# A change to a kernel

A Trainium2 kernel in raw Bass. Each change is traced through the code before it is run; then its result is given, and at the end why.

## The inputs

From the reference program:

~~~python
kernel_name = 'mk_xattn_ffn_d4_seqx_r8_915dc6'
~~~

The reference program's inputs, by name, type and shape:

~~~text
x: float32 [16, 128, 256]
ctx_2048: float32 [16, 128, 256]
mask_Bx1x2048_fk1: float32 [16, 1, 256]
L0_xattn_encoding: float32 [2, 1, 1, 256, 8]
L0_xattn_Wq: float32 [128, 128]
L0_xattn_bq: float32 [128]
L0_xattn_Wk: float32 [128, 128]
L0_xattn_bk: float32 [128]
L0_xattn_Wv: float32 [128, 128]
L0_xattn_bv: float32 [128]
L0_xattn_Wm: float32 [128, 128]
L0_xattn_bm: float32 [128]
L0_ffn_gate_w: float32 [32, 256]
L0_ffn_w1: float32 [32, 256, 176]
L0_ffn_w2: float32 [32, 176, 256]
L0_ffn_w3: float32 [32, 256, 176]
L0_ffn_sw1: float32 [256, 352]
L0_ffn_sw2: float32 [352, 256]
L0_ffn_sw3: float32 [256, 352]
L1_xattn_ln_w: float32 [256]
L1_xattn_ln_b: float32 [256]
L1_xattn_wq: float32 [2048, 256]
L1_xattn_wq_scale: float32 []
L1_xattn_q_in_scale: float32 [256]
L1_xattn_wqx: float32 [2048, 256]
L1_xattn_wqx_scale: float32 []
L1_xattn_qx_in_scale: float32 [256]
L1_xattn_wk: float32 [1024, 256]
L1_xattn_wk_scale: float32 []
L1_xattn_k_in_scale: float32 [256]
L1_xattn_wv: float32 [1024, 256]
L1_xattn_wv_scale: float32 []
L1_xattn_v_in_scale: float32 [256]
L1_xattn_w_kv_x: float32 [2048, 256]
L1_xattn_qln_w: float32 [128]
L1_xattn_qln_b: float32 [128]
L1_xattn_kln_w: float32 [128]
L1_xattn_kln_b: float32 [128]
L1_xattn_qxln_w: float32 [128]
L1_xattn_qxln_b: float32 [128]
L1_xattn_kxln_w: float32 [128]
L1_xattn_kxln_b: float32 [128]
L1_xattn_wproj: float32 [256, 4096]
L1_xattn_proj_w_scale: float32 []
L1_xattn_proj_in_scale: float32 []
L1_xattn_proj_smooth: float32 [4096]
L1_ffn_Wr: float32 [256, 8]
L1_ffn_Wg: float32 [8, 256, 256]
L1_ffn_Wu: float32 [8, 256, 256]
L1_ffn_Wd: float32 [8, 256, 256]
L2_ffn_w_gate: float32 [1024, 256]
L2_ffn_w_up: float32 [1024, 256]
L2_ffn_w_down: float32 [256, 1024]
L2_ffn_ln_weight: float32 [1024]
L3_xattn_Wq: float32 [128, 128]
L3_xattn_bq: float32 [128]
L3_xattn_Wk: float32 [128, 128]
L3_xattn_bk: float32 [128]
L3_xattn_Wv: float32 [128, 128]
L3_xattn_bv: float32 [128]
L3_ffn_w1: float32 [682, 256]
L3_ffn_w3: float32 [682, 256]
L3_ffn_w2: float32 [256, 682]
~~~

## The kernel

This version passes the check below. Parts that the changes do not touch are left out, as marked.

~~~python
from contextlib import ExitStack
import numpy as np
import concourse.bass as bass
from concourse import mybir
F32 = mybir.dt.float32
BF16 = mybir.dt.bfloat16
U16 = mybir.dt.uint16
U32 = mybir.dt.uint32
ALU = mybir.AluOpType
ACT = mybir.ActivationFunctionType
AX = mybir.AxisListType
P = 128
# ... lines 13 to 20 left out
N_EXP, TOP_K, CAP, INTER = 32, 6, 256, 176
SLOTS = N_EXP * CAP
# ... lines 23 to 30 left out
        self.sem, self.base, self.unit = sem, base, unit
    def at(self, n):
        return self.base + n * self.unit
class Signals:
# ... lines 35 to 40 left out
        sem = self.ctx.enter_context(self.nc.semaphore(name))
        self.ends[sem] = 0
        return sem
    def claim(self, name, n, unit=1, own=False):
        if own:
            sem = self.new(name)
        else:
            words = name.split("_")
            kind = words[1] if words[1] in ("d", "p", "v", "a", "g") else words[0]
            pool, at = self.shared.setdefault(kind, []), self.taken.get(kind, 0)
# ... lines 51 to 59 left out
        self.engine, self.sem, self.n = engine, sem, 0
    def mark(self, instruction):
        instruction.then_inc(self.sem, 1)
        self.n += 1
        return self.n
    def after(self, n=None):
# ... lines 66 to 70 left out
        self.bank = [ctx.enter_context(nc.psum_tensor(f"bank{i}", [P, BANK], F32)) for i in range(8)]
# ... lines 72 to 86 left out
        sem = lambda n: self.sig.claim(n, 0, own=True).sem
        self.dve = Chain(nc.vector, sem("dve_order"))
# ... lines 89 to 142 left out
def constants():
# ... lines 144 to 158 left out
    c["c_expert"] = np.tile(np.arange(N_EXP, dtype=np.float32), (P, 1))
    c["c_slot0"] = np.tile(np.arange(N_EXP, dtype=np.float32) * CAP - 1.0, (P, 1))
# ... lines 161 to 163 left out
class TernaryWeights:
    PIECE = 768
    def __init__(self, k, names, width, count, least):
        self.k, self.names, self.width, self.count, self.least = k, names, width, count, least
# ... lines 168 to 194 left out
    def means(self, v, ps):
        return v.tensor_scalar(self.m[:, :], ps[:, 0:3], 1.0 / self.count, self.least, ALU.mult, ALU.max)
# ... lines 197 to 216 left out
class Attention(Stage):
# ... lines 218 to 235 left out
    def starts(self, t, after):
        b, rest = divmod(t - after + self.LEAD, self.heads)
        return b if rest == 0 and 0 <= b < B else None
    def ended(self, t, after):
        b, rest = divmod(t - after + 1, self.heads)
        return b - 1 if rest == 0 and 0 < b <= B else None
    def eighth(self, t, after):
        g, rest = divmod(t - after + 1, 8)
        return g - 1 if rest == 0 and 0 < g <= self.NH // 8 else None
    def quad(self, t):
        q, rest = divmod(t - self.VALUES + 1, 4)
# ... lines 247 to 332 left out
    def loads(self, b):
        i, J = b % self.NST, self.J
        loads = []
        for w, stack in enumerate((self.stack_q, self.stack_k)):
            rows = self.cut[b, w].rearrange("(s j d) c n -> j (d c) s n", j=J, d=self.hd)
            for j in range(J):
                row = 64 * j + self.ROWS
                loads.append((stack[64 * j:row, i, :, :], rows[j]))
                if self.layer == 3:
                    loads.append((stack[row:row + self.MROWS, i, :, :],
                                  self.m_out[b, w].unsqueeze(1).to_broadcast([self.MROWS, self.NS, D])))
        return loads
    def rows(self, h, more=0):
        j = h % self.J
        return slice(64 * j, 64 * j + self.ROWS + self.MROWS + more), h % self.heads // self.J
# ... lines 348 to 390 left out
    def rows_of_ones(self, sp):
        sp.wait_ge(self.v_one.sem, self.v_one.at(1))
        for i in range(self.NST):
            for j in range(self.J):
                row = 64 * j + self.ROWS + self.MROWS
                sp.dma_start(self.stack_k[row:row + self.NX, i, :, :],
                             self.one16[:, :].unsqueeze(1).to_broadcast([self.NX, self.NS, D])).then_inc(self.d_one.sem, 16)
# ... lines 398 to 406 left out
    def store_cut(self, sp, b):
# ... lines 408 to 411 left out
        sp.dma_start(self.cut[b, 0, :, 0:3, :], q[:, 0:1, :].to_broadcast([P, 3, D])).then_inc(d.sem, 16)
        sp.dma_start(self.cut[b, 1, :, 0:3, :], kk[:, :, :]).then_inc(d.sem, 16)
        sp.dma_start(self.cut[b, 0, :, 3:5, :], q[:, 1:2, :].to_broadcast([P, 2, D])).then_inc(d.sem, 16)
# ... lines 415 to 439 left out
    def load_O(self, sp, b):
# ... lines 441 to 445 left out
        sp.dma_start(self.den[:, i, :], self.r_out[b].unsqueeze(1).to_broadcast([self.heads, self.hd, D])).then_inc(self.d_or[i].sem, 16)
# ... lines 447 to 490 left out
    def values(self, t, q):
        b, first = divmod(4 * q, self.heads)
# ... lines 493 to 599 left out
    def maximum(self, v, h):
        g, at = divmod(h, 8)
# ... lines 602 to 611 left out
        at = self.starts(t, 0)
# ... lines 613 to 622 left out
        at = self.starts(t, 4)
# ... lines 624 to 632 left out
        for w, what, after in ((1, "C", 7), (0, "X", 10)):
# ... lines 634 to 642 left out
        at = self.starts(t, 9)
# ... lines 644 to 650 left out
        at = self.ended(t, self.VALUES + 14)
# ... lines 652 to 661 left out
        at = self.ended(t, self.SUM)
# ... lines 663 to 671 left out
        at = self.ended(t, self.SUM + 3)
# ... lines 673 to 711 left out
    def store_maxima(self, a, g):
        b, first = divmod(8 * g, self.heads)
# ... lines 714 to 805 left out
class Combine:
    def __init__(self, k):
        self.k = k
    def allocate(self, ctx):
        self.slot = self.k.sb("slot", [P, B, TOP_K], U32, ctx)
        self.wts = self.k.sb("wts", [P, B, 8], F32, ctx)
    def signals(self):
        claim = self.k.sig.claim
        self.d_row = [claim(f"c_d_row{j}", B, 16, own=True) for j in range(TOP_K)]
        self.v_add = claim("c_v_add", B * TOP_K, own=True)
    def gather(self, g, rows, b, j):
        if b:
            g.wait_ge(self.v_add.sem, self.v_add.at(TOP_K * (b - 1) + j + 1))
        at = bass.IndirectOffsetOnAxis(ap=self.slot[:, b, j:j + 1], axis=0)
        g.indirect_dma_start(rows[:, j, :], None, self.k.obuf, at, bounds_check=SLOTS, oob_is_err=False).then_inc(self.d_row[j].sem, 16)
    def add(self, v, rows, b, j):
        X = self.k.X
        v.wait_ge(self.d_row[j].sem, self.d_row[j].at(b + 1))
        if j:
            v.wait_ge(self.v_add.sem, self.v_add.at(TOP_K * b + j))
        v.scalar_tensor_tensor(X[:, b, :], rows[:, j, :], self.wts[:, b, j:j + 1], X[:, b, :], ALU.mult, ALU.add).then_inc(self.v_add.sem, 1)
class Fp8Weights:
# ... lines 828 to 868 left out
    def centre_kv(self, v, c_):
# ... lines 870 to 874 left out
        c.mark(v.scalar_tensor_tensor(keys, self.wmean[:, c_, :].unsqueeze(2).to_broadcast([P, GROUPS1, HD1]), -1.0 / HD1, keys,
# ... lines 876 to 883 left out
        for at in (0, 4):
# ... lines 885 to 898 left out
    def centred(self, v, n):
# ... lines 900 to 910 left out
        v.scalar_tensor_tensor(rest, mean.unsqueeze(2).to_broadcast([P, heads, HD1]), -1.0 / HD1, x, ALU.mult,
# ... lines 912 to 927 left out
TILES = SLOTS // P
class MoeTop6(Stage):
    NG = 4
    GROUPS = B // NG
# ... lines 932 to 934 left out
    LEFT, HALF = INTER - P, P // 2
    W13 = 2 * P + HALF + INTER - P
    PLACES = (0, P), (HALF, HALF + INTER - P)
    def __init__(self, k, combine, fp8):
        self.k, self.combine, self.fp8 = k, combine, fp8
        self.ctx = ExitStack()
    def allocate(self):
        k, NG = self.k, self.NG
        s = lambda name, shape, dt=F32: k.sb(f"m_{name}", shape, dt, self.ctx)
        self.token = s("token", [P, TILES], U32)
        self.xe = s("xe", [P, self.R, 2, D])
        self.w13 = s("w13", [P, self.R, DC, self.W13])
        with ExitStack() as c:
            s = lambda name, shape, dt=F32: k.sb(f"m_{name}", shape, dt, c)
            self.xn, self.xnT = s("xn", [P, B, D]), s("xnT", [P, DC, B, P])
            self.gate = s("gate", [P, DC, N_EXP])
            self.tri, self.ones16, self.trif = s("tri", [P, P], BF16), s("ones16", [P, P], BF16), s("trif", [P, P])
            self.expert, self.slot0 = s("expert", [P, N_EXP]), s("slot0", [P, N_EXP])
            self.ex, self.total = s("ex", [P, NG, N_EXP]), s("total", [P, N_EXP])
# ... lines 954 to 960 stand in the diff
            self.keep, self.where = s("keep", [P, NG, N_EXP]), s("where", [P, NG, N_EXP])
            self.slotf = s("slotf", [P, B, TOP_K])
            self.stats, self.mv, self.rstd = s("stats", [P, B, 6]), s("mv", [P, B, 2]), s("rstd", [P, B])
            self.sw13, self.sw2 = s("sw13", [P, 2, DC, self.SI]), s("sw2", [P, 3, D])
            self.sg, self.hs = s("sg", [P, 2, BANK]), s("hs", [P, 2, 3, BANK])
        with ExitStack() as c:
            s = lambda name, shape, dt=F32: k.sb(f"m_{name}", shape, dt, c)
            self.fp8.allocate_staging(c)
            self.w2, self.xeT = s("w2", [P, self.R2, 2, D]), s("xeT", [P, 2, DC, CAP])
            self.he, self.sge, self.oe = s("he", [P, 2, 2, CAP]), s("sge", [P, 2, 2, CAP]), s("oe", [P, 2, 2, D])
        self.rows_in = k.xbuf.rearrange("(b p) d -> p b d", p=P)
        self.rows_out = k.obuf[0:SLOTS, :].rearrange("(e s p) d -> e p s d", e=N_EXP, p=P)
        self.signals()
    def signals(self):
        claim, G = self.k.sig.claim, self.GROUPS
        self.d_par = claim("d_par", 6, 16)
        self.d_sw = claim("d_weights", 3, 16)
        self.d_rows = claim("m_d_rows", G, 16)
        self.v_hot, self.p_who, self.v_who, self.v_token = claim("m_v_hot", G), claim("m_p_who", G + 1), claim("m_v_who", G), claim("m_v_token", 1)
        self.v_var, self.g_rstd, self.v_one = claim("v_var", 3), claim("g_rstd", 3), claim("m_v_one", 1)
        self.v_n, self.p_tr, self.a_T = claim("v_n", B), claim("p_tr", B // 2), claim("a_T", B // 2)
        self.p_lg, self.v_lg, self.a_ex, self.v_hit, self.p_cnt, self.v_cnt, self.v_slot = (
            claim(n, G) for n in ("p_lg", "v_lg", "m_a_ex", "m_v_hit", "m_p_cnt", "m_v_cnt", "m_v_slot"))
        self.p_ua, self.p_ub, self.a_sg, self.v_hs = (claim(n, 3 * G) for n in ("p_ua", "p_ub", "a_sg", "v_h"))
        self.p_dn, self.v_dn = claim("p_dn", 2 * G), claim("v_dn", 2 * G)
        E = N_EXP
# ... lines 987 to 995 left out
    def sp(self, sp):
# ... lines 997 to 1001 left out
        sp.dma_start(self.count[:, :], A["c_count"]).then_inc(self.d_par.sem, 16)
        sp.dma_start(self.lane[:, :], A["c_lane"]).then_inc(self.d_par.sem, 16)
# ... lines 1004 to 1006 left out
        for g in range(self.GROUPS):
# ... lines 1008 to 1013 left out
        sp.wait_ge(self.v_dn.sem, self.v_dn.at(2 * self.GROUPS))
# ... lines 1015 to 1017 left out
        self.fp8.load(sp, 1)
        for e in range(self.R, N_EXP):
            self.load_up(sp, e)
            self.load_down(sp, e)
            if e % 2 == 0 and 6 <= e <= 2 * len(self.fp8.cuts):
                self.fp8.load(sp, e // 2 - 1)
            if e == N_EXP - 8:
                self.fp8.load_kv(sp)
    def load_up(self, sp, e):
        r = e % self.R
        if e >= self.R:
            sp.wait_ge(self.p_eb.sem, self.p_eb.at(e - self.R + 1))
        sp.dma_start(self.w13[:, r, :, :], self.k.A["w13"][e]).then_inc(self.d_w13[r].sem, 16)
    def load_down(self, sp, e):
        A, r2 = self.k.A, e % self.R2
        if e >= self.R2:
            sp.wait_ge(self.p_ed.sem, self.p_ed.at(e - self.R2 + 1))
        sp.dma_start(self.w2[:, r2, 0, :], A["w2"][e, 0:P, :]).then_inc(self.d_w2[r2].sem, 16)
        sp.dma_start(self.w2[self.HALF:self.HALF + self.LEFT, r2, 1, :], A["w2"][e, P:INTER, :]).then_inc(self.d_w2[r2].sem, 16)
    def pe(self, t):
# ... lines 1038 to 1056 stand in the diff
            if e < N_EXP:
                self.expert_in(t, e)
            if 1 <= e <= N_EXP:
                self.expert_up(t, e - 1)
            if e >= 2:
                self.expert_down(t, e - 2)
    def transposes(self, t, g):
        for pair in range(2):
            n, b0, ps = 2 * g + pair, 4 * g + 2 * pair, self.k.bank[6 * pair]
            t.wait_ge(self.v_n.sem, self.v_n.at(b0 + 2))
            if n >= 2:
                t.wait_ge(self.a_T.sem, self.a_T.at(n - 1))
            for i in range(2):
                for c_ in range(DC):
# ... lines 1071 to 1077 stand in the diff
        for i in range(4):
            for c_ in range(DC):
                x = t.matmul(ps[:, i * N_EXP:(i + 1) * N_EXP], self.xnT[:, c_, 4 * g + i, :], self.gate[:, c_, :],
                             start=(c_ == 0), stop=(c_ == DC - 1))
        x.then_inc(self.p_lg.sem, 1)
    def counts(self, t, g):
        ps = self.at_bank_of_counts(g)
        t.wait_ge(self.v_hit.sem, self.v_hit.at(g + 1))
        if g == 0:
            t.wait_ge(self.v_one.sem, self.v_one.at(1))
        for i in range(self.NG):
            at = ps[:, i * N_EXP:(i + 1) * N_EXP]
            for m in range(i + 1):
                t.matmul(at, self.ones16[:, :], self.hit[:, g, m, :], start=(m == 0), stop=False)
# ... lines 1092 to 1101 stand in the diff
                         start=(i == 0), stop=(i == self.NG * TOP_K - 1))
        x.then_inc(self.p_who.sem, 1)
    def turn_tokens(self, t):
        t.wait_ge(self.v_who.sem, self.v_who.at(self.GROUPS))
        t.transpose(self.k.bank[0][:, 0:P], self.who[:, :], self.k.ident[:, :]).then_inc(self.p_who.sem, 1)
    def shared_up(self, t, g, n):
        u = 3 * g + n
        r, w = pieces(self.SI)[n]
# ... lines 1110 to 1115 stand in the diff
            x = t.matmul(pa[0:w, :], self.sw13[:, 0, c_, r:r + w], xg[:, c_, :], start=(c_ == 0), stop=(c_ == DC - 1))
        x.then_inc(self.p_ua.sem, 1)
        if u == 1:
            t.wait_ge(self.v_cnt.sem, self.v_cnt.at(1))
        if u >= 2:
            t.wait_ge(self.v_hs.sem, self.v_hs.at(u - 1))
        for c_ in range(DC):
            x = t.matmul(pb[0:w, :], self.sw13[:, 1, c_, r:r + w], xg[:, c_, :], start=(c_ == 0), stop=(c_ == DC - 1))
        x.then_inc(self.p_ub.sem, 1)
    def shared_down(self, t, g, pair):
        ps = self.k.bank[6 + pair]
        t.wait_ge(self.v_hs.sem, self.v_hs.at(3 * g + 3))
        if g:
            t.wait_ge(self.v_dn.sem, self.v_dn.at(2 * (g - 1) + pair + 1))
        for tt in range(2):
            for n, (r, w) in enumerate(pieces(self.SI)):
                x = t.matmul(ps[:, tt * D:(tt + 1) * D], self.hs[0:w, g % 2, n, (2 * pair + tt) * P:(2 * pair + tt + 1) * P],
                             self.sw2[0:w, n, :], start=(n == 0), stop=(n == 2))
        x.then_inc(self.p_dn.sem, 1)
    def expert_in(self, t, e):
# ... lines 1136 to 1138 left out
        if e < 2:
            t.wait_ge(self.v_dn.sem, self.v_dn.at(2 * self.GROUPS))
# ... lines 1141 to 1153 left out
        for ps, at, w, done in ((pa[:, 0:CAP], 0, P, None), (pa[0:self.W13 - 2 * P, CAP:2 * CAP], 2 * P, self.W13 - 2 * P, self.p_ea),
                                (pb[:, 0:CAP], P, P, self.p_eb)):
# ... lines 1156 to 1158 left out
                x.then_inc(done.sem, 1)
    def expert_down(self, t, e):
        i, r2 = e % 2, e % self.R2
        ps = self.k.bank[4 + i]
        t.wait_ge(self.v_he.sem, self.v_he.at(2 * e + 2))
        t.wait_ge(self.d_w2[r2].sem, self.d_w2[r2].at(2 * (e // self.R2 + 1)))
        if e >= 2:
            t.wait_ge(self.v_oe.sem, self.v_oe.at(e - 1))
        for s_ in range(2):
            for n, (lo, hi) in enumerate(self.PLACES):
                x = t.matmul(ps[:, s_ * D:(s_ + 1) * D], self.he[lo:hi, i, n, s_ * P:(s_ + 1) * P], self.w2[lo:hi, r2, n, :],
                             start=(n == 0), stop=(n == 1))
        x.then_inc(self.p_ed.sem, 1)
    def dve(self, v):
        k, c, X, G = self.k, self.k.dve, self.k.X, self.GROUPS
        for n in range(3):
            self.moments(v, n)
            if n:
                self.normalise(v, n - 1)
# ... lines 1178 to 1196 stand in the diff
                self.shared_add(v, g - 1, 1)
# ... lines 1198 to 1206 stand in the diff
        for e in range(N_EXP + 2):
            if 1 <= e <= N_EXP:
                self.expert_product(v, e - 1)
            if e >= 2:
                self.expert_copy(v, e - 2)
            n, odd = divmod(e - 2, 2)
            if not odd and 0 <= n - 2 < len(self.fp8.cuts):
                self.fp8.left(v, n - 2)
            if odd and 0 <= n - 3 < len(self.fp8.cuts):
                self.fp8.third(v, n - 3)
            if odd and 0 <= n < len(self.fp8.cuts):
                self.fp8.centred(v, n)
            if e in (N_EXP - 2, N_EXP):
                self.fp8.centre_kv(v, (e - N_EXP + 2) // 2)
    def moments(self, v, n):
        c = self.k.dve
        bs = self.PARTS[n]
        for b in bs:
            c.mark(v.bn_stats(self.stats[:, b, :], self.k.X[:, b, :]))
        c.after()
        for b in bs:
            c.mark(v.bn_aggr(self.mv[:, b, :], self.stats[:, b, :]))
        c.after()
        at = slice(bs[0], bs[-1] + 1)
        v.tensor_scalar(self.rstd[:, at], self.mv[:, at, 1], EPS, None, ALU.add).then_inc(self.v_var.sem, 1)
    def normalise(self, v, n):
        v.wait_ge(self.g_rstd.sem, self.g_rstd.at(n + 1))
        for b in self.PARTS[n]:
            v.tensor_scalar(self.xn[:, b, :], self.k.X[:, b, :], self.mv[:, b, 0:1], self.rstd[:, b:b + 1],
                            ALU.subtract, ALU.mult).then_inc(self.v_n.sem, 1)
    def spread(self, a, n):
        return a.unsqueeze(len(a.shape)).to_broadcast(list(a.shape) + [n])
    def weights(self, v, g):
        c, NG = self.k.dve, self.NG
# ... lines 1241 to 1247 stand in the diff
    def choose(self, v, g):
        c, NG = self.k.dve, self.NG
        bs, sl = range(NG * g, NG * (g + 1)), slice(NG * g, NG * (g + 1))
        wts, ntop, hot, e, hit = self.combine.wts, self.ntop, self.hot, self.ex[:, :, :], self.hit
        v.wait_ge(self.a_ex.sem, self.a_ex.at(g + 1))
        c.mark(v.tensor_reduce(ntop[:, sl, 1], e, AX.X, ALU.add))
        c.after()
        c.mark(v.reciprocal(ntop[:, sl, 1], ntop[:, sl, 1]))
        c.mark(v.scalar_tensor_tensor(e, e, FLT_MIN, e, ALU.is_ge, ALU.mult))
        c.after()
        c.mark(v.tensor_tensor(e, e, self.spread(ntop[:, sl, 1], N_EXP), ALU.mult))
        c.after()
        c.mark(v.scalar_tensor_tensor(e, e, FLT_MIN, e, ALU.is_ge, ALU.mult))
        c.after()
        for i, b in enumerate(bs):
            c.mark(v.max(wts[:, b, :], self.ex[:, i, :]))
        c.after()
        for i, b in enumerate(bs):
            c.mark(v.max_index(self.topi[:, b, :], wts[:, b, :], self.ex[:, i, :]))
        c.after()
        c.mark(v.tensor_copy(self.topf[:, sl, :], self.topi[:, sl, :]))
        c.after()
        every = self.expert[:, :].unsqueeze(1).unsqueeze(1).to_broadcast([P, NG, TOP_K, N_EXP])
        c.mark(v.tensor_tensor(hot[:, :, :, :], every, self.spread(self.topf[:, sl, 0:TOP_K], N_EXP), ALU.is_equal))
        c.after()
        v.tensor_reduce(hit[:, g, 1:1 + NG, :], hot[:, :, :, :].rearrange("p i k e -> p i e k"), AX.X, ALU.max).then_inc(self.v_hit.sem, 1)
        v.wait_ge(self.v_hit.sem, self.v_hit.at(g + 1))
        c.mark(v.tensor_reduce(self.total[:, :], hit[:, g, :, :].rearrange("p i e -> p e i"), AX.X, ALU.add))
        c.after()
        c.mark(v.tensor_copy(hit[:, g + 1, 0, :], self.total[:, :]))
    def slots(self, v, g):
        c, NG = self.k.dve, self.NG
        sl = slice(NG * g, NG * (g + 1))
        slot, hot = self.combine.slot, self.hot
        counts = self.at_bank_of_counts(g).rearrange("p (b e) -> p b e", b=NG)
        v.wait_ge(self.p_cnt.sem, self.p_cnt.at(g + 1))
        c.mark(v.tensor_scalar(self.keep[:, :, :], counts, float(CAP), None, ALU.is_le))
        v.scalar_tensor_tensor(self.where[:, :, :], counts, -float(SLOTS), self.slot0[:, :].unsqueeze(1).to_broadcast([P, NG, N_EXP]),
                               ALU.add, ALU.add).then_inc(self.v_cnt.sem, 1)
        v.wait_ge(self.v_cnt.sem, self.v_cnt.at(g + 1))
        c.mark(v.tensor_tensor(self.where[:, :, :], self.where[:, :, :], self.keep[:, :, :], ALU.mult))
        c.after()
        c.mark(v.tensor_tensor(hot[:, :, :, :], hot[:, :, :, :], self.where[:, :, :].unsqueeze(2).to_broadcast([P, NG, TOP_K, N_EXP]),
                               ALU.mult))
        c.after()
        c.mark(v.tensor_reduce(self.slotf[:, sl, :], hot[:, :, :, :], AX.X, ALU.add))
        c.after()
        v.tensor_scalar(slot[:, sl, :], self.slotf[:, sl, :], float(SLOTS), None, ALU.add).then_inc(self.v_slot.sem, 1)
    def places(self, v, g):
# ... lines 1297 to 1319 stand in the diff
        v.wait_ge(self.p_who.sem, self.p_who.at(g + 1))
        if g:
            v.wait_ge(self.v_who.sem, self.v_who.at(g))
            v.tensor_tensor(self.who[:, :], self.who[:, :], ps, ALU.add).then_inc(self.v_who.sem, 1)
        else:
            v.tensor_copy(self.who[:, :], ps).then_inc(self.v_who.sem, 1)
    def end_tokens(self, v):
        ps, c = self.k.bank[0], self.k.dve
        v.wait_ge(self.p_who.sem, self.p_who.at(self.GROUPS + 1))
        c.mark(v.tensor_copy(self.who[:, :], ps[:, 0:P]))
        c.after()
        v.scalar_tensor_tensor(self.token[:, :], self.who[:, TILES:2 * TILES], float(P), self.who[:, 0:TILES], ALU.mult,
                               ALU.add).then_inc(self.v_token.sem, 1)
    def shared_product(self, v, g, n):
        u, w = 3 * g + n, pieces(self.SI)[n][1]
        v.wait_ge(self.a_sg.sem, self.a_sg.at(u + 1))
        v.wait_ge(self.p_ub.sem, self.p_ub.at(u + 1))
        if g >= 2:
            v.wait_ge(self.p_dn.sem, self.p_dn.at(2 * (g - 1)))
        v.tensor_tensor(self.hs[0:w, g % 2, n, :], self.sg[0:w, u % 2, :], self.k.bank[3 + 2 * (u % 2)][0:w, :],
                        ALU.mult).then_inc(self.v_hs.sem, 1)
# ... lines 1341 to 1344 left out
                        ALU.add).then_inc(self.v_dn.sem, 1)
    def expert_product(self, v, e):
        i = e % 2
        v.wait_ge(self.p_eb.sem, self.p_eb.at(e + 1))
        if e >= 2:
            v.wait_ge(self.p_ed.sem, self.p_ed.at(e - 1))
        for n, (lo, hi) in enumerate(self.PLACES):
            v.wait_ge(self.a_se.sem, self.a_se.at(2 * e + n + 1))
            v.tensor_tensor(self.he[lo:hi, i, n, :], self.sge[lo:hi, i, n, :],
                            (self.k.bank[2 * i + 1][:, 0:CAP], self.k.bank[2 * i][lo:hi, CAP:2 * CAP])[n],
                            ALU.mult).then_inc(self.v_he.sem, 1)
    def expert_copy(self, v, e):
        i = e % 2
        v.wait_ge(self.p_ed.sem, self.p_ed.at(e + 1))
        if e >= 2:
            v.wait_ge(self.d_oe[i].sem, self.d_oe[i].at(e // 2))
        v.tensor_copy(self.oe[:, i, :, :].rearrange("p s d -> p (s d)"), self.k.bank[4 + i][:, :]).then_inc(self.v_oe.sem, 1)
    def act(self, a):
        for g in range(self.GROUPS):
# ... lines 1364 to 1374 stand in the diff
            if 1 <= e <= N_EXP:
                self.expert_silu(a, e - 1)
            if e >= 3:
                self.store(a, e - 3)
            n, odd = divmod(e - 2, 2)
            if odd and 0 <= n - 2 < len(self.fp8.cuts):
                self.fp8.second(a, n - 2)
            if not odd and 0 <= n - 1 < len(self.fp8.cuts):
                self.fp8.first(a, n - 1)
            if not odd and 0 <= n < len(self.fp8.cuts):
                self.fp8.scaled(a, n)
        for i in range(2):
            a.wait_ge(self.d_oe[i].sem, self.d_oe[i].at(N_EXP // 2))
    def copy_T(self, a, g):
        for pair in range(2):
            n, b0 = 2 * g + pair, 4 * g + 2 * pair
            a.wait_ge(self.p_tr.sem, self.p_tr.at(n + 1))
            a.copy(self.xnT[:, :, b0:b0 + 2, :], self.k.bank[6 * pair][:, :].rearrange("p (c b t) -> p c b t", c=DC, b=2)).then_inc(self.a_T.sem, 1)
    def exp(self, a, g):
        a.wait_ge(self.v_lg.sem, self.v_lg.at(g + 1))
        a.activation(self.ex[:, :, :], self.ex[:, :, :], ACT.Exp).then_inc(self.a_ex.sem, 1)
    def shared_silu(self, a, g, n):
        u, w = 3 * g + n, pieces(self.SI)[n][1]
        a.wait_ge(self.p_ua.sem, self.p_ua.at(u + 1))
        if u >= 2:
            a.wait_ge(self.v_hs.sem, self.v_hs.at(u - 1))
        a.activation(self.sg[0:w, u % 2, :], self.k.bank[2 + 2 * (u % 2)][0:w, :], ACT.Silu).then_inc(self.a_sg.sem, 1)
# ... lines 1402 to 1418 left out
    def pool(self, g):
# ... lines 1420 to 1425 left out
        g.wait_ge(self.d_rows.sem, self.d_rows.at(self.GROUPS))
        for e in range(N_EXP):
# ... lines 1428 to 1434 left out
class MoeTop2(Stage):
    NE, HC, LIMIT, NG = 8, 2, 7.0, 4
    GROUPS = B // NG
    REGION = B * P
    NT = (2 * REGION + NE * (P - 1)) // P
# ... lines 1440 to 1446 left out
    def allocate(self):
        NE, NG, HC, NT = self.NE, self.NG, self.HC, self.NT
        s = lambda name, shape, dt=F32: self.k.sb(f"n_{name}", shape, dt, self.ctx)
        self.xn, self.xnT = s("xn", [P, B, D]), s("xnT", [P, 2, DC, NG, P])
        self.wr, self.expert, self.tile = s("wr", [P, DC, NE]), s("expert", [P, N_EXP]), s("tile", [P, 2, NT])
# ... lines 1452 to 1456 left out
        self.hit, self.before = s("hit", [P, B, NE], BF16), s("before", [P, B + 1, NE], BF16)
        self.where, self.region = s("where", [P, B, NE]), s("region", [P, 2, NE])
        self.slotf, self.slot, self.place = s("slotf", [P, B, 2]), s("slot", [P, B, 2], U32), s("place", [P, B, 2], U32)
# ... lines 1460 to 1469 left out
    def signals(self):
        claim, G, NT = self.k.sig.claim, self.GROUPS, self.NT
# ... lines 1472 to 1476 left out
        self.v_one, self.v_var, self.g_rstd, self.v_n = claim("n_v_one", 1), claim("v_var", G), claim("g_rstd", G), claim("v_n", G)
        self.p_tr, self.a_T = claim("p_tr", 2 * G), claim("a_T", 2 * G)
        self.p_lg, self.v_lg, self.v_df, self.a_df, self.v_hit, self.p_cnt, self.v_cnt, self.v_slot = (
            claim(n, G) for n in ("p_lg", "v_lg", "n_v_df", "n_a_df", "n_v_hit", "n_p_cnt", "n_v_cnt", "n_v_slot"))
# ... lines 1481 to 1485 left out
    def clear(self, sp):
        k, n = self.k, 8
        rows = self.rows_in.rearrange("(e p n r) d -> e p n (r d)", e=self.NE, p=P, n=n)
        for e in range(self.NE):
            sp.dma_start(rows[e], k.zero[:, :].unsqueeze(1).to_broadcast([P, n, FILL])).then_inc(self.d_clear.sem, 16)
# ... lines 1491 to 1505 left out
    def pe(self, t):
        t.wait_ge(self.d_par.sem, self.d_par.at(4))
        for g in range(self.GROUPS + 2):
            if g < self.GROUPS:
                self.transposes(t, g)
            if 1 <= g <= self.GROUPS:
                self.logits(t, g - 1)
            if g >= 2:
                self.counts(t, g - 2)
# ... lines 1515 to 1527 left out
    def transposes(self, t, g):
        t.wait_ge(self.v_n.sem, self.v_n.at(g + 1))
        for pair in range(2):
            n, b0, ps = 2 * g + pair, 4 * g + 2 * pair, self.k.bank[pair]
            if g:
                t.wait_ge(self.a_T.sem, self.a_T.at(n - 1))
# ... lines 1534 to 1537 left out
    def logits(self, t, g):
        ps = self.k.bank[2 + g % 2]
        t.wait_ge(self.a_T.sem, self.a_T.at(2 * g + 2))
        if g >= 2:
            t.wait_ge(self.v_lg.sem, self.v_lg.at(g - 1))
# ... lines 1543 to 1546 left out
        x.then_inc(self.p_lg.sem, 1)
    def counts(self, t, g):
        ps = self.k.bank[4 + g % 2][:, 0:self.NG * self.NE]
        flat = lambda a: a.rearrange("p b e -> p (b e)")
        t.wait_ge(self.v_hit.sem, self.v_hit.at(g + 1))
        if g == 0:
            t.wait_ge(self.v_one.sem, self.v_one.at(1))
        if g >= 2:
            t.wait_ge(self.v_cnt.sem, self.v_cnt.at(g - 1))
        t.matmul(ps, self.ones16[:, :], flat(self.before[:, 4 * g:4 * g + 4, :]), start=True, stop=False)
        t.matmul(ps, self.tri[:, :], flat(self.hit[:, 4 * g:4 * g + 4, :]), start=False, stop=True).then_inc(self.p_cnt.sem, 1)
    def totals(self, t):
        t.matmul(self.k.bank[6][:, 0:self.NE], self.ones16[:, :], self.before[:, B, :], start=True, stop=True).then_inc(self.p_all.sem, 1)
    def rows_T(self, t, j):
        ps = self.k.bank[j % 2]
        t.wait_ge(self.d_xe[j % self.RX].sem, self.d_xe[j % self.RX].at(j // self.RX + 1))
        if j < 2:
            t.wait_ge(self.a_T.sem, self.a_T.at(2 * self.GROUPS))
# ... lines 1565 to 1569 left out
    def up(self, t, j, e):
# ... lines 1571 to 1574 left out
        if j < 2:
            t.wait_ge(self.v_lg.sem, self.v_lg.at(self.GROUPS))
# ... lines 1577 to 1582 left out
    def hidden_T(self, t, j):
        ps = self.k.bank[4 + j % 2]
        t.wait_ge(self.v_h.sem, self.v_h.at(j + 1))
        if j < 2:
            t.wait_ge(self.v_cnt.sem, self.v_cnt.at(self.GROUPS))
# ... lines 1588 to 1603 left out
    def dve(self, v):
# ... lines 1605 to 1607 left out
        for g in range(self.GROUPS + 2):
            if g < self.GROUPS:
                self.normalise(v, g)
            if g + 2 < self.GROUPS:
                self.moments(v, g + 2)
            if 1 <= g <= self.GROUPS:
                self.choose(v, g - 1)
# ... lines 1615 to 1617 left out
        for i in range(self.NT + 3):
# ... lines 1619 to 1622 left out
            if i == 1:
                self.places(v)
# ... lines 1625 to 1636 left out
    def constants(self, v):
# ... lines 1638 to 1644 left out
        c.mark(v.tensor_tensor(self.upto[:, :, :], e.unsqueeze(1).to_broadcast([P, NE, NE]), e.unsqueeze(2).to_broadcast([P, NE, NE]),
# ... lines 1646 to 1655 left out
    def choose(self, v, g):
        c, NE, NG, top, pr = self.k.dve, self.NE, self.NG, self.top, self.pr
        bs, sl = range(NG * g, NG * (g + 1)), slice(NG * g, NG * (g + 1))
        lg = self.lg[:, g % 2]
        v.wait_ge(self.p_lg.sem, self.p_lg.at(g + 1))
        v.tensor_copy(lg.rearrange("p b e -> p (b e)"), self.k.bank[2 + g % 2][:, 0:NG * NE]).then_inc(self.v_lg.sem, 1)
        v.wait_ge(self.v_lg.sem, self.v_lg.at(g + 1))
        for i, b in enumerate(bs):
            c.mark(v.max(top[:, b, :], lg[:, i, :]))
        c.after()
        for i, b in enumerate(bs):
            c.mark(v.max_index(self.topi[:, b, :], top[:, b, :], lg[:, i, :]))
        v.tensor_tensor(pr[:, 0, sl], top[:, sl, 1], top[:, sl, 0], ALU.subtract).then_inc(self.v_df.sem, 1)
        c.after()
        c.mark(v.tensor_copy(self.topf[:, sl, 0:2], self.topi[:, sl, 0:2]))
        c.after()
        c.mark(v.tensor_tensor(self.hot[:, sl, 0, :], self.expert[:, 0:NE].unsqueeze(1).to_broadcast([P, NG, NE]),
                               self.topf[:, sl, 0].unsqueeze(2).to_broadcast([P, NG, NE]), ALU.is_equal))
        c.mark(v.tensor_tensor(self.hot[:, sl, 1, :], self.expert[:, 0:NE].unsqueeze(1).to_broadcast([P, NG, NE]),
                               self.topf[:, sl, 1].unsqueeze(2).to_broadcast([P, NG, NE]), ALU.is_equal))
        c.after()
        c.mark(v.tensor_tensor(self.hit[:, sl, :], self.hot[:, sl, 0, :], self.hot[:, sl, 1, :], ALU.add))
        for b in bs:
            c.after()
            x = v.tensor_tensor(self.before[:, b + 1, :], self.before[:, b, :], self.hit[:, b, :], ALU.add)
            if b == bs[-1]:
                x.then_inc(self.v_hit.sem, 1)
            else:
                c.mark(x)
        v.wait_ge(self.v_hit.sem, self.v_hit.at(g + 1))
# ... lines 1686 to 1692 left out
    def slots(self, v, g):
        c, NG, NE, sl = self.k.dve, self.NG, self.NE, slice(4 * g, 4 * g + 4)
        v.wait_ge(self.p_cnt.sem, self.p_cnt.at(g + 1))
        v.tensor_tensor(self.where[:, sl, :], self.k.bank[4 + g % 2][:, 0:NG * NE].rearrange("p (b e) -> p b e", b=NG),
                        self.region[:, 0, :].unsqueeze(1).to_broadcast([P, NG, NE]), ALU.add).then_inc(self.v_cnt.sem, 1)
        v.wait_ge(self.v_cnt.sem, self.v_cnt.at(g + 1))
        self.by_expert(v, sl, self.where[:, sl, :])
        v.tensor_copy(self.slot[:, sl, :], self.slotf[:, sl, :]).then_inc(self.v_slot.sem, 1)
    def layout(self, v):
# ... lines 1702 to 1708 left out
        c.mark(v.tensor_tensor(self.upto[:, :, :], self.upto[:, :, :], n.unsqueeze(1).to_broadcast([P, NE, NE]), ALU.mult))
# ... lines 1710 to 1713 left out
        c.mark(v.tensor_tensor(self.past[:, :, :], self.incl[:, 0:NE - 1].unsqueeze(1).to_broadcast([P, NT, NE - 1]),
                               self.tile[:, 0, :].unsqueeze(2).to_broadcast([P, NT, NE - 1]), ALU.is_le))
        c.after()
        c.mark(v.tensor_reduce(self.ownf[:, :], self.past[0:1, :, :], AX.X, ALU.add))
        c.mark(v.tensor_tensor(self.pastw[:, :, :], self.past[:, :, :], tiles[:, 1, 0:NE - 1].unsqueeze(1).to_broadcast([P, NT, NE - 1]),
# ... lines 1719 to 1726 left out
    def places(self, v):
        c, NE, pr = self.k.dve, self.NE, self.pr
        before = self.tiles[:, 2, :]
        c.mark(v.tensor_tensor(before, self.incl[:, :], self.tiles[:, 0, :], ALU.subtract))
        c.after()
        c.mark(v.scalar_tensor_tensor(before, before, float(P), self.region[:, 0, :], ALU.mult, ALU.subtract))
        c.after()
        c.mark(v.tensor_scalar(before, before, -1.0, None, ALU.add))
        c.after()
        c.mark(v.tensor_tensor(self.where[:, :, :], self.where[:, :, :], before.unsqueeze(1).to_broadcast([P, B, NE]), ALU.add))
        c.after()
        self.by_expert(v, slice(0, B), self.where[:, :, :])
        v.tensor_copy(self.place[:, :, :], self.slotf[:, :, :]).then_inc(self.v_place.sem, 1)
        v.wait_ge(self.a_df.sem, self.a_df.at(self.GROUPS))
        c.mark(v.tensor_scalar(pr[:, 0, :], pr[:, 1, :], 1.0, None, ALU.add))
        c.after()
        c.mark(v.reciprocal(pr[:, 2, :], pr[:, 0, :]))
        c.after()
        c.mark(v.tensor_tensor(pr[:, 3, :], pr[:, 1, :], pr[:, 2, :], ALU.mult))
        c.after()
# ... lines 1747 to 1768 left out
    def act(self, a):
        for g in range(self.GROUPS + 1):
            if g < self.GROUPS:
                self.copy_T(a, g)
            if g >= 1:
                self.exp(a, g - 1)
# ... lines 1775 to 1781 left out
    def copy_T(self, a, g):
        for pair in range(2):
            n = 2 * g + pair
            a.wait_ge(self.p_tr.sem, self.p_tr.at(n + 1))
            if g >= 2:
                a.wait_ge(self.p_lg.sem, self.p_lg.at(g - 1))
            a.copy(self.xnT[:, g % 2, :, 2 * pair:2 * pair + 2, :],
                   self.k.bank[pair][:, :].rearrange("p (c b t) -> p c b t", c=DC, b=2)).then_inc(self.a_T.sem, 1)
    def exp(self, a, g):
        sl = slice(self.NG * g, self.NG * (g + 1))
        a.wait_ge(self.v_df.sem, self.v_df.at(g + 1))
        a.activation(self.pr[:, 1, sl], self.pr[:, 0, sl], ACT.Exp).then_inc(self.a_df.sem, 1)
# ... lines 1794 to 1808 left out
    def pool(self, g):
        for n in range(self.GROUPS):
# ... lines 1811 to 1814 left out
        for b in range(B):
            if b % 4 == 0:
                g.wait_ge(self.v_slot.sem, self.v_slot.at(b // 4 + 1))
# ... lines 1818 to 1844 left out
class Bitnet(Stage):
    I, IC = I2, I2 // P
# ... lines 1847 to 1850 left out
        I = self.I
# ... lines 1852 to 1861 left out
    def signals(self):
# ... lines 1863 to 1865 left out
        self.v_rx, self.a_rx, self.v_xq, self.p_xT, self.a_xT = (claim(n, B) for n in ("b_v_rx", "b_a_rx", "b_v_xq", "p_tr", "a_T"))
# ... lines 1867 to 2038 left out
class TernaryFfn(Stage):
    NG, HT = 4, HT3
# ... lines 2041 to 2054 left out
    def signals(self):
        claim, NG, HT = self.k.sig.claim, self.NG, self.HT
        self.v_var, self.g_rstd, self.v_n = claim("v_var", 1), claim("g_rstd", 1), claim("v_n", B)
        self.p_tr, self.a_T = claim("p_tr", B // 2), claim("a_T", B // 2)
# ... lines 2059 to 2077 left out
    def transposes(self, t, g, pair):
        m, b0, ps = 2 * g + pair, 4 * g + 2 * pair, self.k.bank[6 + pair]
        t.wait_ge(self.v_n.sem, self.v_n.at(b0 + 2))
        if g:
            t.wait_ge(self.a_T.sem, self.a_T.at(m - 1))
# ... lines 2083 to 2159 left out
    def first_rest(self, v, m):
        g, n = divmod(m, self.HT)
# ... lines 2162 to 2165 left out
    def last_part(self, v, m):
        g, n = divmod(m, self.HT)
# ... lines 2168 to 2191 left out
    def copies(self, a, g):
        flat = lambda x: x.rearrange("p c t -> p (c t)")
        for pair in range(2):
# ... lines 2195 to 2197 left out
            a.copy(self.xf[:, g % 2, :, pair * D:(pair + 1) * D],
                   self.k.bank[6 + pair][:, :].rearrange("p (c t) -> p c t", c=DC)).then_inc(self.a_T.sem, 1)
            yield
        a.wait_ge(self.a_T.sem, self.a_T.at(2 * g + 2))
# ... lines 2202 to 2214 left out
    def first_part(self, a, m):
        g, n = divmod(m, self.HT)
# ... lines 2217 to 2220 left out
    def second_part(self, a, m):
        g, n = divmod(m, self.HT)
# ... lines 2223 to 2227 left out
class Fp8Attention(Stage):
# ... lines 2229 to 2238 left out
    def __init__(self, k, combine, fp8, top2):
# ... lines 2240 to 2243 left out
        for w in self.steps():
            b, v = divmod(w - self.PRE, 8)
            self.made[w] = []
            items = [((0, name, n), bank) for name, n, bank in self.BEFORE.get(w, [])]
# ... lines 2248 to 2264 left out
    def kind(item):
        return {"v": "V", "vx": "V", "o": "O"}.get(item[1], "N")
# ... lines 2267 to 2270 left out
    def batch(self, w, ahead):
        b, v = divmod(w - self.PRE - ahead, 8)
        return b if v == 0 and 0 <= b < B else None
    def heads(self, w):
        return [x for x in self.made.get(w, []) if self.kind(x) == "N"]
# ... lines 2276 to 2278 left out
    def late(self, w):
        return [x for x in self.made.get(w, []) if x not in self.early(w)]
    def allocate(self):
# ... lines 2282 to 2292 left out
        self.rows = s("rows", [P, TOP_K, D])
# ... lines 2294 to 2297 left out
    def signals(self):
        claim, NU = self.k.sig.claim, self.NU
        count = {c: sum(self.kind(x) == c for x in self.items) for c in "NVO"}
# ... lines 2301 to 2305 left out
        self.p_turn, self.a_turn = claim("p_tr", len(self.turn_of)), claim("a_T", len(self.turn_of))
        self.p_pj = claim("p_ua", len(self.items))
        self.a_sq, self.v_hv, self.v_hn = claim("a_sg", count["N"]), claim("f_v_hv", count["N"]), claim("f_v_hn", count["N"])
        self.g_hr, self.a_V, self.v_out = claim("f_g_hr", count["N"]), claim("f_a_V", count["V"]), claim("v_dn", count["O"])
# ... lines 2310 to 2362 left out
    def scores(self, t, u):
        b, v = divmod(u, 8)
        cross, n = divmod(v, 4)
# ... lines 2366 to 2374 left out
    def values(self, t, u):
        b, v = divmod(u, 8)
        cross, n = divmod(v, 4)
        t.wait_ge(self.a_turn.sem, self.a_turn.at(self.turn_of["P", u] + 1))
# ... lines 2379 to 2421 left out
    def dve(self, v):
# ... lines 2423 to 2426 left out
        for w in self.steps():
# ... lines 2428 to 2432 left out
            for x in self.made.get(w - 1, []):
# ... lines 2434 to 2449 left out
    def prepare(self, v, w):
        c = self.k.dve
        b = self.batch(w, self.MOMENTS)
        if b is not None:
            v.wait_ge(self.combine.v_add.sem, self.combine.v_add.at(TOP_K * (b + 1)))
# ... lines 2455 to 2474 left out
        for j in range(TOP_K):
# ... lines 2476 to 2523 left out
    def scale_heads(self, v, item):
# ... lines 2525 to 2531 left out
        v.tensor_tensor(by_head(self.raw[:, r, :]), by_head(self.bank_of[item][:, :]),
                        self.factors(item).unsqueeze(2).to_broadcast([P, self.HPB, HD1]), ALU.mult).then_inc(self.v_hn.sem, 1)
# ... lines 2534 to 2554 left out
        at = lambda x: x.rearrange("p (r n) -> p r n", r=3)
# ... lines 2556 to 2601 left out
            a.wait_ge(self.p_turn.sem, self.p_turn.at(self.turn_of["P", u - 3] + 1))
# ... lines 2603 to 2606 left out
    def smooth(self, a, u):
        v, ps = u % 8, self.k.bank[7]
        a.wait_ge(self.p_o.sem, self.p_o.at(u + 1))
        if u >= self.NCB:
            b, last = divmod(u - self.NCB, 8)
# ... lines 2612 to 2645 left out
    def pool(self, g):
        for w in self.steps():
# ... lines 2648 to 2657 left out
            for j in range(TOP_K):
# ... lines 2659 to 2679 left out
    def round_z(self, g, b):
        zb, zm, zq = self.z_flat(b)
        g.wait_ge(self.v_zm.sem, self.v_zm.at(b + 1))
        if b + 1 < B:
            g.wait_ge(self.combine.v_add.sem, self.combine.v_add.at(TOP_K * (b + 1) + 4))
# ... lines 2685 to 2691 left out
    def divide(self, g, u):
        pm = self.Pm[:, u % 3, :].rearrange("p (h t) -> p h t", h=self.HPB)
        g.wait_ge(self.v_rs.sem, self.v_rs.at(u + 1))
        g.tensor_tensor(pm, pm, self.rs[:, u % 3, :].unsqueeze(2).to_broadcast([P, self.HPB, P]), ALU.mult).then_inc(self.g_P.sem, 1)
# ... lines 2696 to 2830 left out
~~~

## The check

Each version is built for the chip and then run in the instruction-level simulator with its race detector on. The run must end, and the outputs must be finite and agree with the reference within bounds. A version can fail by a data race, a semaphore race, a deadlock, NaN or inf, wrong values, a read of memory that it has not written, or a refusal by the build. The simulator fills memory that was never written with NaN and refuses most reads of bytes that still belong to an earlier tile.

## Change 1, to the kernel above

~~~diff
--- before.py
+++ after.py
@@ -954,7 +954,7 @@
             self.topi, self.topf, self.ntop = s("topi", [P, B, 8], U32), s("topf", [P, B, 8]), s("ntop", [P, B, 2])
             self.hot = s("hot", [P, NG, TOP_K, N_EXP])
             self.hit = s("hit", [P, self.GROUPS + 1, 1 + NG, N_EXP], BF16)
-            self.count, self.lane = s("count", [P, P]), s("lane", [P, 1])
+            self.count, self.count16, self.lane = s("count", [P, P]), s("count16", [P, P], BF16), s("lane", [P, 1])
             self.cut, self.cutf = s("cut", [P, 2, NG, TOP_K], U32), s("cutf", [P, 2, NG, TOP_K])
             self.in_tile, self.at_place = s("in_tile", [P, NG, TOP_K, 2, TILES], BF16), s("at_place", [P, NG, TOP_K, P], BF16)
             self.who = s("who", [P, P])
@@ -1038,19 +1038,22 @@
         t.wait_ge(self.d_par.sem, self.d_par.at(6))
         for g in range(self.GROUPS):
             self.transposes(t, g)
+            if g == 2:
+                self.counts(t, 0)
             self.logits(t, g)
-            if g == 1:
-                self.counts(t, 0)
         t.wait_ge(self.d_sw.sem, self.d_sw.at(3))
+        self.shared_up(t, 0, 0)
         for g in range(self.GROUPS):
-            self.shared_up(t, g, 0)
+            more = g + 1 < self.GROUPS
             self.shared_up(t, g, 1)
-            if g + 1 < self.GROUPS:
+            self.tokens(t, g)
+            if more:
                 self.counts(t, g + 1)
-            self.tokens(t, g)
-            if g + 1 == self.GROUPS:
+            self.shared_up(t, g, 2)
+            if more:
+                self.shared_up(t, g + 1, 0)
+            else:
                 self.turn_tokens(t)
-            self.shared_up(t, g, 2)
             self.shared_down(t, g, 0)
             self.shared_down(t, g, 1)
         for e in range(N_EXP + 2):
@@ -1071,7 +1074,7 @@
                     x = t.transpose(ps[:, (c_ * 2 + i) * P:(c_ * 2 + i + 1) * P], self.xn[:, b0 + i, c_ * P:(c_ + 1) * P], self.k.ident[:, :])
             x.then_inc(self.p_tr.sem, 1)
     def at_bank(self, g):
-        return self.k.bank[1 if g else 7][:, g * self.NG * N_EXP:(g + 1) * self.NG * N_EXP]
+        return self.k.bank[{0: 7, 1: 4}.get(g, 1)][:, g * self.NG * N_EXP:(g + 1) * self.NG * N_EXP]
     def logits(self, t, g):
         ps = self.at_bank(g)
         t.wait_ge(self.a_T.sem, self.a_T.at(2 * g + 2))
@@ -1092,10 +1095,14 @@
             x = t.matmul(at, self.tri[:, :], self.hit[:, g, i + 1, :], start=False, stop=True)
         x.then_inc(self.p_cnt.sem, 1)
     def at_bank_of_counts(self, g):
-        return self.k.bank[5 if g == 0 else 0][:, g * self.NG * N_EXP:(g + 1) * self.NG * N_EXP]
+        return self.k.bank[1 if g else 5][:, 0:self.NG * N_EXP]
     def tokens(self, t, g):
         ps = self.k.bank[0]
         t.wait_ge(self.v_hot.sem, self.v_hot.at(g + 1))
+        if g:
+            t.wait_ge(self.v_who.sem, self.v_who.at(g))
+        else:
+            t.wait_ge(self.a_T.sem, self.a_T.at(2 * self.GROUPS))
         for i in range(self.NG * TOP_K):
             b, j = divmod(i, TOP_K)
             x = t.matmul(ps[:, 0:P], self.in_tile[:, b, j, :, :].rearrange("p m n -> p (m n)"), self.at_place[:, b, j, :],
@@ -1110,6 +1117,8 @@
         pa, pb = self.k.bank[2 + 2 * (u % 2)], self.k.bank[3 + 2 * (u % 2)]
         xg = self.xnT[:, :, 4 * g:4 * g + 4, :].rearrange("p c b t -> p c (b t)")
         t.wait_ge(self.a_T.sem, self.a_T.at(2 * g + 2))
+        if u == 1:
+            t.wait_ge(self.v_lg.sem, self.v_lg.at(2))
         if u >= 2:
             t.wait_ge(self.a_sg.sem, self.a_sg.at(u - 1))
         for c_ in range(DC):
@@ -1178,19 +1187,18 @@
         self.normalise(v, 2)
         v.wait_ge(self.d_par.sem, self.d_par.at(6))
         c.mark(v.tensor_copy(self.tri[:, :], self.trif[:, :]))
+        c.mark(v.tensor_copy(self.count16[:, :], self.count[:, :]))
         c.mark(v.memset(self.hit[:, 0, 0, :], 0.0))
         v.tensor_copy(self.ones16[:, :], k.ones[:, :]).then_inc(self.v_one.sem, 1)
         self.weights(v, 0)
         self.choose(v, 0)
         self.slots(v, 0)
+        self.places(v, 0)
+        self.weights(v, 1)
+        self.choose(v, 1)
+        self.shared_product(v, 0, 0)
         for g in range(G):
             more = g + 1 < G
-            if more:
-                self.weights(v, g + 1)
-            self.shared_product(v, g, 0)
-            if more:
-                self.choose(v, g + 1)
-            self.places(v, g)
             self.shared_product(v, g, 1)
             if g:
                 self.shared_add(v, g - 1, 0)
@@ -1198,9 +1206,15 @@
             self.gather_tokens(v, g)
             if more:
                 self.slots(v, g + 1)
+            self.shared_product(v, g, 2)
+            if more:
+                self.places(v, g + 1)
+                self.shared_product(v, g + 1, 0)
             else:
                 self.end_tokens(v)
-            self.shared_product(v, g, 2)
+            if g + 2 < G:
+                self.weights(v, g + 2)
+                self.choose(v, g + 2)
         self.shared_add(v, G - 1, 0)
         self.shared_add(v, G - 1, 1)
         self.fp8.parameters(v)
@@ -1241,7 +1255,7 @@
         sl = slice(NG * g, NG * (g + 1))
         ntop, e = self.ntop, self.ex[:, :, :]
         lg = self.at_bank(g).rearrange("p (b e) -> p b e", b=NG)
-        v.wait_ge(self.p_lg.sem, self.p_lg.at(self.GROUPS if g else 1))
+        v.wait_ge(self.p_lg.sem, self.p_lg.at(self.GROUPS if g >= 2 else g + 1))
         c.mark(v.tensor_reduce(ntop[:, sl, 0], lg, AX.X, ALU.max))
         c.after()
         v.tensor_tensor(e, lg, self.spread(ntop[:, sl, 0], N_EXP), ALU.subtract).then_inc(self.v_lg.sem, 1)
@@ -1297,23 +1311,26 @@
         c, NG = self.k.dve, self.NG
         sl = slice(NG * g, NG * (g + 1))
         slot, tile = self.combine.slot[:, sl, :], self.in_tile
+        v.wait_ge(self.v_slot.sem, self.v_slot.at(g + 1))
         if g:
             v.wait_ge(self.p_who.sem, self.p_who.at(g))
-        else:
-            v.wait_ge(self.v_slot.sem, self.v_slot.at(1))
         c.mark(v.tensor_scalar(self.cut[:, 0, :, :], slot, 7, None, ALU.logical_shift_right))
         c.mark(v.tensor_scalar(self.cut[:, 1, :, :], slot, P - 1, None, ALU.bitwise_and))
         c.after()
         c.mark(v.tensor_copy(self.cutf[:, :, :, :], self.cut[:, :, :, :]))
         c.after()
-        count = lambda n: self.count[:, 0:n].unsqueeze(1).unsqueeze(1).to_broadcast([P, NG, TOP_K, n])
-        c.mark(v.tensor_tensor(tile[:, :, :, 0, :], count(TILES), self.spread(self.cutf[:, 0, :, :], TILES), ALU.is_equal))
+        c.mark(v.tensor_tensor(tile[:, :, :, 0, :], self.count[:, 0:TILES].unsqueeze(1).unsqueeze(1).to_broadcast([P, NG, TOP_K, TILES]), self.spread(self.cutf[:, 0, :, :], TILES), ALU.is_equal))
         c.after()
         for i in range(NG):
             c.mark(v.tensor_scalar(tile[:, i, :, 1, :], tile[:, i, :, 0, :], float(NG * g + i), None, ALU.mult))
         c.after()
         c.mark(v.tensor_scalar(tile[:, :, :, 0, :], tile[:, :, :, 0, :], self.lane[:, 0:1], None, ALU.mult))
-        v.tensor_tensor(self.at_place[:, :, :, :], count(P), self.spread(self.cutf[:, 1, :, :], P), ALU.is_equal).then_inc(self.v_hot.sem, 1)
+        for n in range(NG * TOP_K):
+            i, j = divmod(n, TOP_K)
+            x = v.tensor_scalar(self.at_place[:, i, j, :], self.count16[:, :], self.cutf[:, 1, i, j:j + 1], None, ALU.is_equal)
+            if n < NG * TOP_K - 1:
+                c.mark(x)
+        x.then_inc(self.v_hot.sem, 1)
         c.after()
     def gather_tokens(self, v, g):
         ps = self.k.bank[0][:, 0:P]
@@ -1364,11 +1381,15 @@
             self.copy_T(a, g)
             if g == 1:
                 self.exp(a, 0)
+        self.exp(a, 1)
+        self.shared_silu(a, 0, 0)
         for g in range(self.GROUPS):
+            self.shared_silu(a, g, 1)
+            self.shared_silu(a, g, 2)
             if g + 1 < self.GROUPS:
-                self.exp(a, g + 1)
-            for n in range(3):
-                self.shared_silu(a, g, n)
+                self.shared_silu(a, g + 1, 0)
+            if g + 2 < self.GROUPS:
+                self.exp(a, g + 2)
         for e in range(N_EXP + 3):
             if e < N_EXP:
                 self.copy_xeT(a, e)
~~~

### Trace

1. Hunks in order.
 - Allocation: adds `count16` `[P, P]` BF16, 256 bytes per partition.
 - `pe`: `counts(0)` moves to trip 2, between transposes and logits. `shared_up(0, 0)` is hoisted. Each trip becomes up 1, tokens, next counts, up 2, next up 0 (or `turn_tokens`), downs.
 - `at_bank`: logits go to bank 7 (g=0), bank 4 (g=1) and bank 1 (g=2, 3).
 - `at_bank_of_counts`: bank 5 for g=0, otherwise bank 1, columns 0:128. `tokens` gains waits on `v_who` and `a_T`.
 - `shared_up`: at u=1 waits for `v_lg` 2.
 - `dve`: casts `count16` and reorders weights, choose, slots, places and products.
 - `weights`: `p_lg` target is 1, 2, 4, 4.
 - `places`: always waits `v_slot`; `at_place` is made by 24 `tensor_scalar` instructions.
 - `act`: silu and exp are reordered.

2. Sizes. Logit slices are `NG * N_EXP` = 128 columns wide. `copy_T` and `transposes` use B in fours, and the old bank 1 slice for the last g must fit 512 columns. GROUPS = 4 fits this and the indices below; each slice lies in one bank. `TILES` = 8192/128 = 64, so `in_tile` flattened gives 128 columns, as bank 0 needs. SBUF grows by 256 bytes; the total cannot be formed from the printed lines.

3. Does PE reach `counts(0)` without a cycle? It waits for `v_hit` 1. DVE `choose(0)` waits for `a_ex` 1. ACT issues `exp(0)` after `copy_T(1)`, which needs `p_tr` 4 from transposes(1), already issued. `exp(0)` also needs `v_lg` 1, from `weights(0)` after `p_lg` 1. transposes(2) needs `a_T` 3 and 4, both from `copy_T(0)` and `copy_T(1)`. The chain closes. PE then issues `logits(2)`, waiting for `a_T` 6. ACT `copy_T(2)` follows `exp(0)`, so it is reached.

4. Prologue of DVE: `slots(0)` takes `p_cnt` 1, and `places(0)` takes `v_slot` 1 and raises `v_hot` to 1. `weights(1)` needs `p_lg` 2, past. `choose(1)` needs `a_ex` 2 from `exp(1)`, which ACT issues after all copies, and these need transposes(3). PE reaches that after `logits(2)` with no further DVE wait. `shared_product(0, 0)` needs u=0 from PE and silu(0,0); `shared_up(0, 0)` waits only for `d_sw` and `a_T` 2.

5. Trip g=0. PE u=1 needs `v_lg` 2 and `v_cnt` 1, both met in the prologue. `tokens(0)` needs `v_hot` 1 and `a_T` 8. `counts(1)` needs `v_hit` 2, from `choose(1)`. u=2 needs `a_sg` 1 and `v_hs` 1. u=3 needs `a_sg` 2 and `v_hs` 2. DVE gives product(0,1), gather at `p_who` 1, `slots(1)` at `p_cnt` 2, product(0,2), `places(1)`, product(1,0), then `weights(2)`. Down(0) needs `v_hs` 3. ACT runs silu u=1, 2, 3, then `exp(2)`, whose `v_lg` 3 comes after product(1,0), whose own silu is ahead of `exp(2)`. No cycle.

6. Trip g=1. PE u=4 needs `v_hs` 3. `tokens(1)` needs `v_hot` 2 and `v_who` 1. `counts(2)` needs `v_hit` 3 from `choose(2)`, which stands at the end of DVE trip 0. u=6 needs `v_hs` 5, product(1,1). Product(2,0) waits for `p_dn` 2, which PE raised in trip 0. Down(1, pair) waits for `v_dn` 1 or 2, from `shared_add(0, ...)` placed before gather(1).

7. Last trip g=3. PE: u=10 needs `v_hs` 9; tokens(3) needs `v_hot` 4 and `v_who` 3; u=11 needs `v_hs` 10; `turn_tokens` needs `v_who` 4. DVE does product u=10, adds, gather(3) giving `v_who` 4, product u=11, then `end_tokens` at `p_who` 5. PE does u=11 before the turn and DVE's product u=11 is before `end_tokens`, so neither blocks the other. Product(3,0) used `p_dn` 4, down(1,1), issued in PE trip 1. The u order 0..11 is the same on PE, ACT and DVE, so every `u + 1` wait names the right increment.

8. Bank 4 now carries `logits(1)` in columns 128:256. Does u=1, whose `pa` is bank 4, overwrite or collide with the DVE read? `weights(1)` reads it twice: the reduce, closed by `c.after()`, then the subtraction raising `v_lg` to 2. PE holds at `t.wait_ge(self.v_lg.sem, self.v_lg.at(2))` before `pa`. Bank 5 is covered by `v_cnt` 1; the `keep` read precedes that incrementing read on the same queue. The Trainium skill's page on the Vector engine says an op does not start until the pipe empties, but that one that is not held starts earlier, and calls this no data-visibility fence. Here the earlier op only reads, and its reads precede the later op's completion.

9. Bank 1 is shared by logits 2 and 3 (columns 256:512) and counts 1, 2, 3 (columns 0:128). Does the start of counts ruin logits? The PSUM page of the Trainium skill says a first matmul clears bits over the bank, not data. `logits(2)` and `logits(3)` are finished groups before `counts(1)` in PE order, so nothing still accumulates there. Does PE collide with DVE? `counts(1)` runs after `choose(1)` raised `v_hit` 2, and DVE's next bank 1 access is `slots(1)` after `p_cnt` 2. `weights(2)` reads bank 1 after that; `counts(2)` waits for `v_hit` 3, set by `choose(2)` later on DVE. The same holds for `weights(3)` and `counts(3)` with `v_hit` 4. `slots(g)` reads of the old counts are closed by its own `v_cnt` wait and `c.after()` before the next `choose`.

10. Bank 0: transposes end with `a_T` 8 before `tokens(0)`. Each later `tokens(g)` waits for `v_who` g, the gather's read. Banks 6 and 7 are first reused by down(0), after `v_hs` 3, later than `weights(0)` in DVE order and, for bank 6, after `a_T` 8. Bank 4's first use is earlier than before: could a previous stage still read it? `logits(1)` waits for `a_T` 4 on ACT, and those copies stand behind DVE work through `v_n`. Both reading queues are FIFO and past the previous stage by then.

11. SBUF reuse. `ex` is single: `weights(1)` writes it after `choose(0)`'s last readers passed `c.after()`, and `exp` follows `v_lg`. `hot` lives from `choose(g)` to `slots(g)`; the order choose 1, slots 1, choose 2, slots 2 never overlaps. `hit[:, g + 1, 0, :]` is written at the end of `choose(g)` and `counts(g+1)` waits for `v_hit` g+2. `in_tile` and `at_place` are rewritten after `p_who` g. `hs` with g % 2 is guarded by `p_dn`.

12. New instructions in `places`. Input `count16` `[P, 128]` BF16, output `at_place[:, i, j, :]` `[P, 128]` BF16, scalar `cutf[:, 1, i, j:j+1]` `[P, 1]` F32: a pointer scalar may have its own dtype. Values 0..127 are exact in BF16, so equality gives the same one-hot rows. `count16` is written after `d_par` 6 and marked; later `c.after()` calls precede `places(0)`. `cutf` is closed by `c.after()`. The 24 writes are disjoint.

13. Only the 24th carries `v_hot`. Are the first 23 and the `lane` multiply complete for PE? VectorE is strict FIFO, so the last completion follows the others. The first 23 are also marked, and the trailing `c.after()` covers those. No mark is skipped or doubled; `v_hot` gets one increment per g, matching `claim("m_v_hot", G)`.

14. Expert phase: `expert_in` for e < 2 waits for `v_dn` 8, raised after `slots(3)` and `end_tokens` on DVE, so banks 0 and 1 are free. The omitted pool lines wait for `v_var`, `v_token` or `p_xT`, whose meanings do not change.

15. Weighing: no fault was met. The riskiest new access is `logits(1)` in bank 4 ahead of u=1, closed by the `v_lg` 2 wait; next is counts beside logits in bank 1, closed by the `v_hit` waits. Some doubt stays on the unformed space total. The forecast is a pass.

Verdict before the run: it passes the check (chance of passing: 90 in 100).

### Result

The version passed the check. It also gave the right result on a Trainium2 chip.

## Why change 1 passed

A near version failed with a data race:

~~~text
RaceCondition: Single-core race (core 0)
READ(slot) without proper synchronization with prior op WRITE(slot) which is DVE instruction #586, but this READ is only synchronized with DVE instructions through #585.
Prior Instruction I-19482 : DVE TensorScalarPtr wait:S[dve_order]>=181 out=[dt.uint32@slot_set+24:[[96, 128], [1, 24]]] in=[dt.float32@m_slotf_set+24:[[96, 128], [1, 24]], 8192] op0=AluOpType.add reverse0=False op1=AluOpType.bypass reverse1=False apply_transpose=False is_tensor_scalar_addr=False is_scalar_tensor_tensor=False is_tensor_tensor_scan=False negate_second_output=False  update:S[m_v_slot_9]++1
[cut]
~~~

From that version to this one:

~~~diff
--- before.py
+++ after.py
@@ -1312,8 +1312,7 @@
         sl = slice(NG * g, NG * (g + 1))
         slot, tile = self.combine.slot[:, sl, :], self.in_tile
+        v.wait_ge(self.v_slot.sem, self.v_slot.at(g + 1))
         if g:
             v.wait_ge(self.p_who.sem, self.p_who.at(g))
-        else:
-            v.wait_ge(self.v_slot.sem, self.v_slot.at(1))
         c.mark(v.tensor_scalar(self.cut[:, 0, :, :], slot, 7, None, ALU.logical_shift_right))
         c.mark(v.tensor_scalar(self.cut[:, 1, :, :], slot, P - 1, None, ALU.bitwise_and))
~~~

The riskiest place is the read of `slot` in `places(g)` for g above 0. The moved calls now run `self.slots(v, g + 1)`, `self.shared_product(v, g, 2)`, `self.places(v, g + 1)`. The last write in `slots` raises only `v_slot`, so `c.after()` does not name it. The line that keeps it right is `v.wait_ge(self.v_slot.sem, self.v_slot.at(g + 1))`.

The near version waited on `v_slot` only in its `else` branch, at g = 0. Its message names the write `slot_set+24` with update `m_v_slot`. With 4 × 6 = 24 elements per group that is `slots(1)`, so the reader is likely the first `tensor_scalar` of `places(1)`. Its `p_who` 1 came from `tokens(0)`, before that write, and `shared_product(0, 2)` waits for nothing later than it. DVE program order alone did not count.

The old kernel had the same if/else but was protected. `shared_product(g, 0)` preceded `places(g)` and waited for `p_ub`. That matmul followed `shared_down(g - 1, ...)`, which waits for `v_hs` 3g, a product issued after `slots(g)`.

The rule comes from the message. The Vector engine page agrees: the DRAIN does not make a same-engine read-after-write safe. The near version on a chip: not run.

The trace in hindsight. The forecast was right, but the riskiest read was never closed. Step 1 records that `places` "always waits `v_slot`"; step 4 uses it for g = 0 alone, and step 11 goes through SBUF reuse without `slot`. Steps 8 and 9 hold on banks 4 and 1.

Step 4 is false: "with no further DVE wait". `transposes(3)` waits for `v_n` 14 and 16; `normalise` issues these before `weights(0)`, so no cycle follows.

Step 10, on the previous stage's use of bank 4, and step 14, on the pool, rested on left-out lines. Step 2 inferred GROUPS = 4, which fits the printed slices. The result settles the open space total and, for the simulator and the one chip run, the bank 4 handover.

To carry over. When calls on VectorE are reordered so that a consumer follows its producer more closely, list each buffer passed between them and find a wait that covers the last write, or an explicit drain, for every trip; a wait through another engine that served the old order may now name something earlier.
